# A change to a kernel

A Trainium2 kernel in raw Bass. Each change is traced through the code before it is run; then its result is given, and at the end why.

## The inputs

From the reference program:

~~~python
kernel_name = 'mk_dlrm_tower_d1_rec_r8_b8f143'
~~~

The reference program's inputs, by name, type and shape:

~~~text
dense_ctx: float32 [2048, 16]
ids: int32 [2048, 39]
tbl_0: float32 [1000, 32]
tbl_1: float32 [125000, 32]
tbl_2: float32 [12500, 32]
tbl_3: float32 [12500, 32]
tbl_4: float32 [1000, 32]
tbl_5: float32 [1250, 32]
tbl_6: float32 [1000, 32]
tbl_7: float32 [1000, 32]
tbl_8: float32 [12500, 32]
tbl_9: float32 [1000, 32]
tbl_10: float32 [1000, 32]
tbl_11: float32 [1000, 32]
tbl_12: float32 [1250, 32]
tbl_13: float32 [125000, 32]
tbl_14: float32 [1000, 32]
tbl_15: float32 [1000, 32]
tbl_16: float32 [125000, 32]
tbl_17: float32 [1250, 32]
tbl_18: float32 [125000, 32]
tbl_19: float32 [1250, 32]
tbl_20: float32 [1250, 32]
tbl_21: float32 [125000, 32]
tbl_22: float32 [125000, 32]
tbl_23: float32 [12500, 32]
tbl_24: float32 [1000, 32]
tbl_25: float32 [12500, 32]
tbl_26: float32 [1000, 32]
tbl_27: float32 [125000, 32]
tbl_28: float32 [1250, 32]
tbl_29: float32 [1000, 32]
tbl_30: float32 [1000, 32]
tbl_31: float32 [1000, 32]
tbl_32: float32 [1250, 32]
tbl_33: float32 [1000, 32]
tbl_34: float32 [1250, 32]
tbl_35: float32 [1250, 32]
tbl_36: float32 [1250, 32]
tbl_37: float32 [1000, 32]
tbl_38: float32 [12500, 32]
W_top1: float32 [757, 512]
b_top1: float32 [512]
W_top2: float32 [512, 256]
b_top2: float32 [256]
W_top3: float32 [256, 1]
L0_rec_w: float32 [32, 741, 32]
~~~

## The kernel

This version passes the check below.

~~~python
import numpy as np
import concourse.bass as bass
from concourse import mybir
from contextlib import ExitStack
P = 128
F = 39
D = 32
B = 2048
NB = 512
NT = B // NB
TPG = NB // P
C = P // D
NG = -(-F // C)
DENSE = 16
H1, H2 = 512, 256
PAIRS = F * (F - 1) // 2
HG, HOT = 7, 3
HP, HK = 125, 8
def fields_in(g):
    return min(C, F - C * g)
HOT_SLICES = {1: (0, (8, 10, 8, 8)), 2: (1, (8, 8, 8)), 7: (0, (10, 8, 8, 8)), 8: (0, (10, 8, 10, 10))}
HOT_CHUNKS = sorted(HOT_SLICES)
def gathered(g):
    return HOT_SLICES[g][0] if g in HOT_SLICES else fields_in(g)
def slices_of(g):
    return max(HOT_SLICES[g][1])
def slice_fields(g, k):
    return [x for x, n in enumerate(HOT_SLICES[g][1]) if n > k]
HOT_COLS = {}
HOT_ROWS = {}
HOT_FIELD_COLS = 0
HOT_TABLE_ROWS = 0
for g in HOT_CHUNKS:
    HOT_COLS[g] = HOT_FIELD_COLS
    HOT_FIELD_COLS += TPG * len(HOT_SLICES[g][1])
    for x, n in enumerate(HOT_SLICES[g][1]):
        HOT_ROWS[g, x] = HOT_TABLE_ROWS
        HOT_TABLE_ROWS += n
SLICES_PER_TILE = sum(slices_of(g) for g in HOT_CHUNKS)
UNITS = [(j // C, gi, j) for j in range(F) for gi in range(j // C + 1) if C * gi < j]
NU = len(UNITS)
FIRST = [min(u for u in range(NU) if UNITS[u][0] == g) for g in range(NG)] + [NU]
UPS = 2
NS = NU // UPS
UPB = 4
NBAT = NU // UPB
SPB = UPB // UPS
UPT = P // C
NZ = -(-(PAIRS + DENSE) // P)
def place_sums():
    free = [(t, v % 4, C * (v // 4)) for t in range(NZ) for v in range(UPT)
            if not (t == NZ - 1 and v % 4 == 0 and C * (v // 4) < DENSE)]
    places, rest = [], []
    for g, gi, j in UNITS:
        n = min(C, j - C * gi)
        rest = [r for r in rest if not free or r[0][0] == free[0][0]]
        fits = sorted((r for r in rest if r[1] >= n), key=lambda r: r[1]) if n < C else []
        if fits:
            (tile, quad, row), room = fits[0]
            rest.remove(fits[0])
        else:
            (tile, quad, row), room = free.pop(0), C
        places.append((tile, quad, row))
        if room > n:
            rest.append(((tile, quad, row + n), room - n))
    return places
PLACES = place_sums()
SELW = 2 * D - 1
ER = 4
PW = 8
NPW = NU // PW
WR = 6
ES = 3
OS = 3
PR = 4
XE = 4
PREPS = {0: (2,), 3: (3,), 11: (4,), 19: (5,), 27: (6,)}
PREP_UNITS = [(0, 8)] + [(8 + 32 * k, 40 + 32 * k) for k in range(6)]
BEGIN = ((1, (), range(10)), (0, (0,), ()), (2, (0,), range(8)))
FIRST_TILE = ((3, 0, 1, ()), (7, 0, None, (2, 2, 2, 3, 3, 3, 4, 4, 4, 4)), (4, 0, 6, ()), (8, 0, None, (7, 7, 7, 8, 8, 8, 9, 9, 9, 9)),
              (5, 0, 10, ()), (6, 0, 16, ()), (9, 0, 35, ()), (0, 1, 40, ()),
              (1, 1, None, (41, 41, 42, 42, 43, 43, 44, 44, 45, 45)), (2, 1, 46, (46, 46, 47, 47, 48, 48, 49, 49)))
OTHER_TILES = ((3, 0, 0, ()), (4, 0, 3, ()), (5, 0, 7, ()), (6, 0, 12, ()),
               (7, 0, None, (13, 14, 15, 16, 17, 18, 19, 19, 20, 20)), (8, 0, None, (21, 22, 23, 24, 25, 26, 27, 27, 28, 28)),
               (9, 0, 31, ()), (0, 1, 34, ()), (1, 1, None, (35, 36, 37, 38, 39, 40, 40, 41, 41, 42)),
               (2, 1, 43, (43, 44, 45, 46, 47, 48, 49, 49)))
def chunks_of_tile(t):
    return [x for x in (OTHER_TILES if t else FIRST_TILE) if t + x[1] < NT]
ORDER = [(0, g) for g, turn, slices in BEGIN] + [(t + nxt, g) for t in range(NT) for g, nxt, turn, slices in chunks_of_tile(t)]
POS = {c: n for n, c in enumerate(ORDER)}
GATHERED = [c for c in ORDER if gathered(c[1])]
GPOS = {c: n for n, c in enumerate(GATHERED)}
LOOKED = [c for c in ORDER if c[1] in HOT_SLICES]
LPOS = {c: n for n, c in enumerate(LOOKED)}
LOOK_BEFORE = {c: sum(slices_of(x[1]) for x in LOOKED[:n]) for n, c in enumerate(LOOKED)}
assert len(ORDER) == NT * NG == len(POS)
def rows_count(c):
    n = GPOS[c]
    return sum(16 * TPG * gathered(GATHERED[x][1]) for x in range(n % ER, n + 1, ER))
TURNS, TAKES, COMPLETE, INDICES, STACKS = {}, {}, {}, {}, {}
for t in range(NT):
    for g, nxt, turn, slices in chunks_of_tile(t):
        c = (t + nxt, g)
        if turn is not None:
            TURNS.setdefault(NBAT * t + turn, []).append(c)
        for k, b in enumerate(slices):
            TAKES.setdefault(NBAT * t + b, []).append((c, k))
        COMPLETE.setdefault(NBAT * t + max(slices or (turn,)), []).append(c)
        if slices:
            INDICES.setdefault(max(0, NBAT * t + slices[0] - 4), []).append(c)
for b, cs in COMPLETE.items():
    for c in cs:
        n = NG * c[0] + c[1] - ES
        free = NBAT * (n // NG) + (FIRST[n % NG + 1] - 1) // UPB + 1
        STACKS.setdefault(max(b + 2, free), []).append(c)
MLP = ([(1, m, k) for m in range(H1 // P) for k in range(NZ)]
       + [(2, m, k) for m in range(H2 // P) for k in range(H1 // P)]
       + [(3, 0, k) for k in range(H2 // P)])
LAYER_INPUTS = {1: NZ, 2: H1 // P, 3: H2 // P}
ITEM = {(1, m): m for m in range(H1 // P)} | {(2, m): H1 // P + m for m in range(H2 // P)} | {(3, 0): H1 // P + H2 // P}
NI = len(ITEM)
def spread_mlp(last):
    work = {}
    for b in range(3, 39 if last else 48):
        slices = sum(list(x[3]).count(b) for x in OTHER_TILES if not (last and x[1]))
        work[b] = 3 * slices + (2 if any(x[2] == b for x in OTHER_TILES) else 0)
    taken = []
    for n in range(len(MLP)):
        b = min(work, key=lambda b: (work[b], b))
        work[b] += 4
        taken.append(b)
    return sorted(taken)
MLP_AT = {last: spread_mlp(last) for last in (False, True)}
def mlp_pieces(batch, last):
    return [piece for piece, b in zip(MLP, MLP_AT[last]) if b == batch]
def ends_tile(tile):
    return max(u for u in range(NU) if PLACES[u][0] == tile)
OPENS = {u for u in range(NU) if PLACES[u][:2] not in [p[:2] for p in PLACES[:u]]}
CLOSES = {u for u in range(NU) if PLACES[u][:2] not in [p[:2] for p in PLACES[u + 1:]]}
OPENS_TILE = {u for u in OPENS if PLACES[u][0] not in [p[0] for p in PLACES[:u]]}
EARLY = {b: [(m, k) for m in range(2) for k in range(NZ - 1) if b == 40 + 5 * m + k] for b in range(40, NBAT)}
def tower(nc, tables, ids, hot_ids, hot_rows, dense, w, w1, b1, w2, b2, w3, sel_in, ident_in, y):
    F32, F32R, I32 = mybir.dt.float32, mybir.dt.float32r, mybir.dt.int32
    F16, BF16 = mybir.dt.float16, mybir.dt.bfloat16
    ALU, ACT = mybir.AluOpType, mybir.ActivationFunctionType
    with ExitStack() as ctx:
        def sb(name, shape, dt=F32):
            return ctx.enter_context(nc.sbuf_tensor(name, shape, dt))
        def sem(name):
            return ctx.enter_context(nc.semaphore(name))
        w4 = sb("w4", [P, WR, PW * P], F32R)
        eT = sb("eT", [P, NG + XE, NB])
        e_rows = sb("e_rows", [P, ER, TPG, P])
        parts = sb("parts", [P, 2, 2, NB], F32R)
        e4 = sb("e4", [P, ES, C, NB], F32R)
        prod = sb("prod", [P, PR, UPS, NB])
        zT = sb("zT", [P, 2, NZ, NB])
        h1 = sb("h1", [P, H1 // P, NB])
        w1s = sb("w1s", [P, NZ, H1])
        w2s = sb("w2s", [P, H1 // P, H2])
        w3s = sb("w3s", [P, H2 // P])
        b1s = sb("b1s", [P, H1 // P])
        b2s = sb("b2s", [P, H2 // P])
        tb = sb("tb", [P, 3, HOT_TABLE_ROWS * D], BF16)
        hot_idx = sb("hot_idx", [P, 2, C * NB], F16)
        one_hot = sb("one_hot", [P, OS, C * NB], BF16)
        idx = sb("idx", [P, NT, F * TPG], I32)
        ids16 = sb("ids16", [P, 2, P], F16)
        sel = sb("sel", [P, SELW])
        ident = sb("ident", [P, P])
        dense_g = sb("dense_g", [P, NT, TPG, DENSE])
        row8 = sb("row8", [P, HK])
        row10 = sb("row10", [P, 10])
        pause = sb("pause", [P, 512])
        h2 = zT[:, :, NZ - H2 // P:NZ, :]
        y_sb = h1[0:1, 0, :]
        zroom = zT[:, 1, :, :].rearrange("p k n -> p (k n)")
        hroom = h1[:, :, :].rearrange("p m n -> p (m n)")
        w_in_room = hroom[:, 0:2 * NB]
        w_hi_room = hroom[:, 2 * NB:4 * NB].bitcast(F32R)
        ids_f = prod[:, 0, :, :].rearrange("p u n -> p (u n)")[:, 0:NT * HOT_FIELD_COLS]
        def table_room(g):
            first, rows = HOT_ROWS[g, 0], sum(HOT_SLICES[g][1])
            if g == HOT_CHUNKS[-1]:
                first = 0
            return zroom[0:HP, first * D:(first + rows) * D]
        def table_part(g, part):
            first, rows = HOT_ROWS[g, 0], sum(HOT_SLICES[g][1])
            return tb[0:HP, part, first * D:(first + rows) * D]
        scratch = nc.dram_tensor("scratch", (NT, NG, C, 2, D, NB), F32, kind="Internal").ap()
        w_parts = nc.dram_tensor("w_parts", (2, D, NU * P), F32, kind="Internal").ap()
        hot16 = nc.dram_tensor("hot16", (NT * HOT_FIELD_COLS, P), F16, kind="Internal").ap()
        u_ps = ctx.enter_context(nc.psum_tensor("u_ps", [P, 2, UPS, NB], F32))
        z_ps = ctx.enter_context(nc.psum_tensor("z_ps", [P, 2, NB], F32))
        t_ps = ctx.enter_context(nc.psum_tensor("t_ps", [P, NB], F32))
        m_ps = ctx.enter_context(nc.psum_tensor("m_ps", [P, NB], F32))
        end_ps = [m_ps[:, :], t_ps[:, :], u_ps[:, 0, 0, :], u_ps[:, 0, 1, :],
                  u_ps[:, 1, 0, :], u_ps[:, 1, 1, :], z_ps[:, 0, :]]
        s_idx = sem("s_idx")
        s_ident = sem("s_ident")
        s_row8 = sem("s_row8")
        s_sel = sem("s_sel")
        s_dense = sem("s_dense")
        s_mlpw = sem("s_mlpw")
        s_idf = sem("s_idf")
        s_idt = sem("s_idt")
        s_id16 = sem("s_id16")
        s_hot16 = sem("s_hot16")
        s_row = sem("s_row")
        s_table = [sem(f"s_table{g}") for g in HOT_CHUNKS]
        s_thi = sem("s_thi")
        s_tres = sem("s_tres")
        s_tmid = sem("s_tmid")
        s_tlo = sem("s_tlo")
        s_wraw = sem("s_wraw")
        s_whi = sem("s_whi")
        s_wlo = sem("s_wlo")
        s_wout = sem("s_wout")
        s_w4 = [sem(f"s_w4{r}") for r in range(WR)]
        s_rows = [sem(f"s_rows{r}") for r in range(ER)]
        s_tp = sem("s_tp")
        s_eh = sem("s_eh")
        s_et = sem("s_et")
        s_el = sem("s_el")
        s_scr = [sem(f"s_scr{r}") for r in range(2)]
        s_e4 = [sem(f"s_e4{r}") for r in range(ES)]
        s_pad = sem("s_pad")
        s_hidx = [sem(f"s_hidx{r}") for r in range(2)]
        s_hot = sem("s_hot")
        s_look = sem("s_look")
        s_u = sem("s_u")
        s_mul = sem("s_mul")
        s_red = sem("s_red")
        s_zc = sem("s_zc")
        s_m = sem("s_m")
        s_mc = sem("s_mc")
        s_y = sem("s_y")
        s_pause = sem("s_pause")
        def chunk_no(t, g):
            return NG * t + g
        def e_slot(t, g):
            return NG + g if t % 2 and g < XE else g
        def step_after(t, g):
            return NS * t + -(-FIRST[g + 1] // UPS)
        block = ctx.enter_context(nc.Block())
        @block.gpsimd
        def _(pool):
            pool.wait_ge(s_idx, 16)
            paused = 0
            for c in GATHERED:
                t, g = c
                r = GPOS[c] % ER
                if GPOS[c] >= ER:
                    pool.wait_ge(s_tp, GPOS[c] - ER + 1)
                for q in range(gathered(g)):
                    f = C * g + q
                    for n in range(TPG):
                        pool.indirect_dma_start(
                            e_rows[:, r, n, D * q:D * q + D], None, tables[f],
                            bass.IndirectOffsetOnAxis(ap=idx[:, t, f * TPG + n:f * TPG + n + 1], axis=0),
                        ).then_inc(s_rows[r], 16)
                        if GPOS[c] > 1:
                            if paused:
                                pool.wait_ge(s_pause, paused)
                            nc.gpsimd.memset(pause[:, :], 0.0).then_inc(s_pause, 1)
                            paused += 1
        @block.sync
        def _(sp):
            def load_weights(k):
                a, b = PREP_UNITS[k]
                n = (b - a) * D
                if k > 0:
                    sp.wait_ge(s_wout, 32 * k)
                sp.dma_start(w_in_room[:, 0:n], w[:, a * P:b * P].rearrange("a (s n) -> a s n", s=C)).then_inc(s_wraw, 16)
            def store_weights(k):
                a, b = PREP_UNITS[k]
                n = (b - a) * D
                sp.wait_ge(s_whi, k + 1)
                sp.dma_start(w_parts[0][:, a * P:b * P].rearrange("a (s n) -> a s n", s=C),
                             w_hi_room[:, 0:n].bitcast(F32)).then_inc(s_wout, 16)
                sp.wait_ge(s_wlo, k + 1)
                sp.dma_start(w_parts[1][:, a * P:b * P].rearrange("a (s n) -> a s n", s=C),
                             w_in_room[:, 0:n]).then_inc(s_wout, 16)
            def bring_piece(t, p):
                n = NPW * t + p
                if n >= NPW * NT:
                    return
                if t == 0:
                    prep = [k for k, (a, b) in enumerate(PREP_UNITS) if a <= PW * p < b][0]
                    sp.wait_ge(s_wout, 32 * (prep + 1))
                if n >= WR:
                    sp.wait_ge(s_u, (n - WR + 1) * PW // UPS)
                for r in range(4):
                    sp.dma_start(w4[D * r:D * r + D, n % WR, :].bitcast(F32),
                                 w_parts[r // 2][:, PW * P * p:PW * P * (p + 1)]).then_inc(s_w4[n % WR], 16)
            def load_table(g):
                if g == HOT_CHUNKS[-1]:
                    sp.wait_ge(s_tlo, 2)
                room = table_room(g)
                for x, n in enumerate(HOT_SLICES[g][1]):
                    at = HOT_ROWS[g, x] - HOT_ROWS[g, 0]
                    sp.dma_start(room[:, at * D:(at + n) * D], tables[C * g + HOT_SLICES[g][0] + x].rearrange("(p k) c -> p (k c)", k=n)
                                 ).then_inc(s_table[HOT_CHUNKS.index(g)], 16)
            def load_hot_indices(c):
                t, g = c
                n = LPOS[c]
                if n >= 2:
                    before = LOOKED[n - 2]
                    sp.wait_ge(s_hot, LOOK_BEFORE[before] + slices_of(before[1]))
                cols = len(HOT_SLICES[g][1]) * TPG
                first = t * HOT_FIELD_COLS + HOT_COLS[g]
                src = hot16[first:first + cols, :].rearrange("(o c) p -> o (c p)", o=1).broadcast_to([HP, cols * P])
                sp.dma_start(hot_idx[0:HP, n % 2, 0:cols * P], src).then_inc(s_hidx[n % 2], 16)
            def store_parts(c):
                t, g = c
                n = POS[c]
                rows = D * fields_in(g)
                here = scratch[t, g, 0:fields_in(g)]
                sp.wait_ge(s_eh, n + 1)
                sp.dma_start(here[:, 0], parts[0:rows, n % 2, 0, :].bitcast(F32)).then_inc(s_scr[n % 2], 16)
                sp.wait_ge(s_el, n + 1)
                sp.dma_start(here[:, 1], parts[0:rows, n % 2, 1, :].bitcast(F32)).then_inc(s_scr[n % 2], 16)
            def stack_chunk(c):
                t, g = c
                n = chunk_no(t, g)
                nj = fields_in(g)
                if n >= ES:
                    sp.wait_ge(s_u, step_after((n - ES) // NG, (n - ES) % NG))
                sp.wait_ge(s_scr[POS[c] % 2], 32 * (POS[c] // 2 + 1))
                for r in range(2):
                    sp.dma_start(e4[2 * D * r:2 * D * (r + 1), n % ES, 0:nj, :].bitcast(F32),
                                 scratch[t, g, 0:nj].rearrange("j h a n -> (h a) j n")).then_inc(s_e4[n % ES], 16)
            sp.dma_start(idx[:, :, :], ids.rearrange("t p n -> p t n")).then_inc(s_idx, 16)
            sp.dma_start(ident[:, :], ident_in).then_inc(s_ident, 16)
            load_table(1)
            load_weights(0)
            sp.dma_start(row8[:, :], hot_rows).then_inc(s_row8, 16)
            sp.wait_ge(s_id16, 1)
            for half in range(2):
                rows = NT * HOT_FIELD_COLS // 2
                sp.dma_start(hot16[half * rows:(half + 1) * rows, :], ids16[0:rows, half, :]).then_inc(s_hot16, 16)
            load_table(2)
            sp.wait_ge(s_hot16, 32)
            load_hot_indices((0, 1))
            load_hot_indices((0, 2))
            sp.dma_start(sel[:, :], sel_in).then_inc(s_sel, 16)
            load_table(7)
            sp.dma_start(dense_g[:, :, :, :], dense.rearrange("t p n d -> p t (n d)").rearrange("p t (n d) -> p t n d", d=DENSE)).then_inc(s_dense, 16)
            store_weights(0)
            load_weights(1)
            bring_piece(0, 0)
            store_parts((0, 1))
            stack_chunk((0, 1))
            store_weights(1)
            load_weights(2)
            store_parts((0, 0))
            stack_chunk((0, 0))
            for p in range(1, 5):
                bring_piece(0, p)
            load_table(8)
            store_parts((0, 2))
            stack_chunk((0, 2))
            for dst, src in ((w1s[:, :, :], w1), (w2s[:, :, :], w2), (w3s[:, :], w3), (b1s[:, :], b1), (b2s[:, :], b2)):
                sp.dma_start(dst, src).then_inc(s_mlpw, 16)
            for t in range(NT):
                for b in range(NBAT):
                    if t == 0 and b in PREPS:
                        for k in PREPS[b]:
                            store_weights(k)
                            if k + 1 < len(PREP_UNITS):
                                load_weights(k + 1)
                    for c in COMPLETE.get(NBAT * t + b - 1, ()):
                        store_parts(c)
                    for c in STACKS.get(NBAT * t + b, ()):
                        stack_chunk(c)
                    if b * UPB % PW == 0:
                        p = b * UPB // PW + WR - 1
                        bring_piece(t + p // NPW, p % NPW)
                    for c in INDICES.get(NBAT * t + b, ()):
                        load_hot_indices(c)
        @block.tensor
        def _(pe):
            def transpose_ids():
                pe.wait_ge(s_idf, 1)
                pe.wait_ge(s_ident, 16)
                rows = NT * HOT_FIELD_COLS // 2
                for half in range(2):
                    last = nc.tensor.transpose(m_ps[0:rows, half * P:half * P + P], ids_f[:, half * rows:(half + 1) * rows], ident[:, :])
                last.then_inc(s_idt, 1)
            def turn(c):
                pe.wait_ge(s_rows[GPOS[c] % ER], rows_count(c))
                if POS[c] > 0:
                    pe.wait_ge(s_et, POS[c])
                n = D * gathered(c[1])
                for b in range(TPG):
                    last = nc.tensor.transpose(t_ps[0:n, b * P:b * P + P], e_rows[:, GPOS[c] % ER, b, 0:n], ident[:, :])
                last.then_inc(s_tp, 1)
            def look_up(c, k):
                t, g = c
                if k == 0 and POS[c] > 0:
                    pe.wait_ge(s_et, POS[c])
                if k == 0 and t == 0:
                    pe.wait_ge(s_tlo, HOT_CHUNKS.index(g) + 1)
                n = LOOK_BEFORE[c] + k
                pe.wait_ge(s_hot, n + 1)
                q0, sizes = HOT_SLICES[g]
                for part in range(3):
                    for here, x in enumerate(slice_fields(g, k)):
                        col = (HOT_ROWS[g, x] + k) * D
                        last = nc.tensor.matmul(t_ps[D * (q0 + x):D * (q0 + x + 1), :], tb[0:HP, part, col:col + D],
                                                one_hot[0:HP, n % OS, here * NB:(here + 1) * NB],
                                                start=k == 0 and part == 0, stop=k == sizes[x] - 1 and part == 2,
                                                skip_group_check=True)
                last.then_inc(s_look, 1)
            def interact(t, n):
                s = NS * t + n
                if s >= 2:
                    pe.wait_ge(s_mul, s - 1)
                slots = [e_slot(t, UNITS[UPS * n + i][1]) for i in range(UPS)]
                for i in range(UPS):
                    u = UPS * n + i
                    g, gi, j = UNITS[u]
                    if u in FIRST:
                        c = chunk_no(t, g)
                        pe.wait_ge(s_e4[c % ES], 32 * (c // ES + 1))
                    if u % PW == 0:
                        p = NPW * t + u // PW
                        pe.wait_ge(s_w4[p % WR], 64 * (p // WR + 1))
                    place = i if slots[0] <= slots[1] else 1 - i
                    p = NPW * t + u // PW
                    last = nc.tensor.matmul(u_ps[:, s % 2, place, :], w4[:, p % WR, (u % PW) * P:(u % PW + 1) * P],
                                            e4[:, chunk_no(t, g) % ES, j - C * g, :], start=True, stop=True)
                last.then_inc(s_u, 1)
            def add_dense(t):
                bank = (NZ * t + NZ - 1) % 2
                pe.wait_ge(s_dense, 16)
                for b in range(TPG):
                    nc.tensor.matmul(z_ps[0:DENSE, bank, b * P:b * P + P], dense_g[:, t, b, :],
                                     ident[:, :], start=False, stop=False, skip_group_check=True)
            def reduce(t, batch):
                pe.wait_ge(s_mul, NS * t + SPB * (batch + 1))
                if batch == NBAT - 1:
                    add_dense(t)
                for n in range(SPB * batch, SPB * (batch + 1)):
                    slots = [e_slot(t, UNITS[UPS * n + i][1]) for i in range(UPS)]
                    for i in range(UPS):
                        u = UPS * n + i
                        tile, quad, row = PLACES[u]
                        z = NZ * t + tile
                        if u in OPENS_TILE and z >= 2:
                            pe.wait_ge(s_zc, z - 1)
                        place = i if slots[0] <= slots[1] else 1 - i
                        last = nc.tensor.matmul(z_ps[D * quad:D * quad + D, z % 2, :],
                                                sel[:, D - 1 - row:2 * D - 1 - row], prod[:, (NS * t + n) % PR, place, :],
                                                start=u in OPENS, stop=u in CLOSES, skip_group_check=True)
                    last.then_inc(s_red, 1)
            def mlp_piece(t, layer, m, k):
                if (layer, m, k) == (1, 0, 0):
                    pe.wait_ge(s_mlpw, 16 * 5)
                    pe.wait_ge(s_zc, NZ * (t + 1))
                elif k == 0:
                    pe.wait_ge(s_mc, NI * t + ITEM[layer, m])
                stop = k == LAYER_INPUTS[layer] - 1
                if layer == 1:
                    last = nc.tensor.matmul(m_ps[:, :], w1s[:, k, m * P:m * P + P], zT[:, t % 2, k, :], start=k == 0, stop=stop)
                elif layer == 2:
                    last = nc.tensor.matmul(m_ps[:, :], w2s[:, k, m * P:m * P + P], h1[:, k, :], start=k == 0, stop=stop)
                else:
                    last = nc.tensor.matmul(m_ps[0:1, :], w3s[:, k:k + 1], h2[:, t % 2, k, :], start=k == 0, stop=stop)
                if stop:
                    last.then_inc(s_m, 1)
            def early_piece(t, m, k):
                if (m, k) == (0, 0):
                    pe.wait_ge(s_mc, NI * t)
                if (m, k) == (1, 0):
                    pe.wait_ge(s_et, len(ORDER))
                pe.wait_ge(s_zc, NZ * t + k + 1)
                nc.tensor.matmul(end_ps[m], w1s[:, k, m * P:m * P + P], zT[:, t % 2, k, :], start=k == 0, stop=False)
            def finish(t):
                pe.wait_ge(s_mul, NS * (t + 1))
                for m in (2, 3):
                    for k in range(NZ - 1):
                        if k == NZ - 2:
                            pe.wait_ge(s_zc, NZ * t + NZ - 1)
                        nc.tensor.matmul(end_ps[m], w1s[:, k, m * P:m * P + P], zT[:, t % 2, k, :], start=k == 0, stop=False)
                reduce(t, NBAT - 1)
                pe.wait_ge(s_zc, NZ * (t + 1))
                for m in range(H1 // P):
                    nc.tensor.matmul(end_ps[m], w1s[:, NZ - 1, m * P:m * P + P], zT[:, t % 2, NZ - 1, :],
                                     start=False, stop=True).then_inc(s_m, 1)
                for k in range(H1 // P):
                    pe.wait_ge(s_mc, NI * t + k + 1)
                    for m in range(H2 // P):
                        last = nc.tensor.matmul(end_ps[ITEM[2, m]], w2s[:, k, m * P:m * P + P], h1[:, k, :],
                                                start=k == 0, stop=k == H1 // P - 1)
                        if k == H1 // P - 1:
                            last.then_inc(s_m, 1)
                for k in range(H2 // P):
                    pe.wait_ge(s_mc, NI * t + ITEM[2, k] + 1)
                    last = nc.tensor.matmul(end_ps[ITEM[3, 0]][0:1, :], w3s[:, k:k + 1], h2[:, t % 2, k, :],
                                            start=k == 0, stop=k == H2 // P - 1)
                last.then_inc(s_m, 1)
            transpose_ids()
            for g, turned, slices in BEGIN:
                if turned:
                    turn((0, g))
                for k in slices:
                    look_up((0, g), k)
            pe.wait_ge(s_sel, 16)
            for t in range(NT):
                for b in range(NBAT):
                    for x in range(SPB):
                        interact(t, SPB * b + x)
                    if t:
                        for piece in mlp_pieces(b, t == NT - 1):
                            mlp_piece(t - 1, *piece)
                    if b:
                        reduce(t, b - 1)
                    elif t:
                        reduce(t - 1, NBAT - 1)
                    for c in TURNS.get(NBAT * t + b, ()):
                        turn(c)
                    for c, k in TAKES.get(NBAT * t + b, ()):
                        look_up(c, k)
                    if t == NT - 1:
                        for m, k in EARLY.get(b, ()):
                            early_piece(t, m, k)
            finish(NT - 1)
        @block.scalar
        def _(act):
            def take_chunk(c):
                t, g = c
                n = POS[c]
                rows = D * fields_in(g)
                if n >= 2:
                    act.wait_ge(s_scr[n % 2], 32 * (n // 2))
                if g in HOT_SLICES:
                    act.wait_ge(s_look, LOOK_BEFORE[c] + slices_of(g))
                else:
                    act.wait_ge(s_tp, GPOS[c] + 1)
                nc.scalar.copy(parts[0:rows, n % 2, 0, :], t_ps[0:rows, :]).then_inc(s_eh, 1)
                before = t - 2 if g < XE else t - 1
                if before >= 0:
                    act.wait_ge(s_mul, NS * (before + 1))
                nc.scalar.copy(eT[0:rows, e_slot(t, g), :], t_ps[0:rows, :]).then_inc(s_et, 1)
            def weights_high(k):
                a, b = PREP_UNITS[k]
                n = (b - a) * D
                act.wait_ge(s_wraw, 16 * (k + 1))
                nc.scalar.copy(w_hi_room[:, 0:n], w_in_room[:, 0:n]).then_inc(s_whi, 1)
            def table_high(g):
                n = HOT_CHUNKS.index(g)
                act.wait_ge(s_table[n], 16 * len(HOT_SLICES[g][1]))
                nc.scalar.copy(table_part(g, 0), table_room(g)).then_inc(s_thi, 1)
            def table_middle(g):
                act.wait_ge(s_tres, HOT_CHUNKS.index(g) + 1)
                nc.scalar.copy(table_part(g, 1), table_room(g)).then_inc(s_tmid, 1)
            def take_z(t, tile):
                z = NZ * t + tile
                act.wait_ge(s_red, NS * t + ends_tile(tile) // UPS + 1)
                nc.scalar.copy(zT[:, t % 2, tile, :], z_ps[:, z % 2, :]).then_inc(s_zc, 1)
            def take_mlp(t, layer, m, src):
                act.wait_ge(s_m, NI * t + ITEM[layer, m] + 1)
                if layer == 1:
                    if m == 0 and t > 0:
                        act.wait_ge(s_y, 16 * t)
                    nc.scalar.activation(h1[:, m, :], src, ACT.Relu, bias=b1s[:, m:m + 1]).then_inc(s_mc, 1)
                elif layer == 2:
                    nc.scalar.activation(h2[:, t % 2, m, :], src, ACT.Relu, bias=b2s[:, m:m + 1]).then_inc(s_mc, 1)
                else:
                    nc.scalar.copy(y_sb, src[0:1, :]).then_inc(s_mc, 1)
                    act.wait_ge(s_mc, NI * (t + 1))
                    act.dma_start(y[t:t + 1, :], y_sb).then_inc(s_y, 16)
            act.wait_ge(s_idx, 16)
            f = ids_f.rearrange("p (t n) -> p t n", t=NT)
            for g in HOT_CHUNKS:
                first = (C * g + HOT_SLICES[g][0]) * TPG
                n = len(HOT_SLICES[g][1]) * TPG
                last = nc.scalar.copy(f[:, :, HOT_COLS[g]:HOT_COLS[g] + n], idx[:, :, first:first + n])
            last.then_inc(s_idf, 1)
            act.wait_ge(s_idt, 1)
            rows = NT * HOT_FIELD_COLS // 2
            nc.scalar.copy(ids16[0:rows, :, :].rearrange("r h p -> r (h p)"), m_ps[0:rows, 0:2 * P]).then_inc(s_id16, 1)
            table_high(1)
            table_middle(1)
            weights_high(0)
            table_high(2)
            table_middle(2)
            take_chunk((0, 1))
            weights_high(1)
            take_chunk((0, 0))
            table_high(7)
            table_middle(7)
            take_chunk((0, 2))
            table_high(8)
            table_middle(8)
            for t in range(NT):
                for b in range(NBAT):
                    if t == 0 and b in PREPS:
                        for k in PREPS[b]:
                            weights_high(k)
                    if t:
                        for layer, m, k in mlp_pieces(b, t == NT - 1):
                            if k == LAYER_INPUTS[layer] - 1:
                                take_mlp(t - 1, layer, m, m_ps[:, :])
                    for tile in range(NZ):
                        done = ends_tile(tile) // UPB + 1
                        if done == b:
                            take_z(t, tile)
                        elif t and done == NBAT and b == 0:
                            take_z(t - 1, tile)
                    for c in COMPLETE.get(NBAT * t + b, ()):
                        take_chunk(c)
            t = NT - 1
            take_z(t, NZ - 1)
            for layer, m in ITEM:
                take_mlp(t, layer, m, end_ps[ITEM[layer, m]])
            act.wait_ge(s_y, 16 * NT)
        @block.vector
        def _(dve):
            def split_chunk(c):
                t, g = c
                n = POS[c]
                rows = D * fields_in(g)
                dve.wait_ge(s_et, n + 1)
                nc.vector.tensor_tensor(parts[0:rows, n % 2, 1, :], eT[0:rows, e_slot(t, g), :],
                                        parts[0:rows, n % 2, 0, :].bitcast(F32), ALU.subtract).then_inc(s_el, 1)
            def weights_low(k):
                a, b = PREP_UNITS[k]
                n = (b - a) * D
                dve.wait_ge(s_whi, k + 1)
                nc.vector.tensor_tensor(w_in_room[:, 0:n].bitcast(F32R), w_in_room[:, 0:n], w_hi_room[:, 0:n].bitcast(F32),
                                        ALU.subtract).then_inc(s_wlo, 1)
            def table_rest(g):
                dve.wait_ge(s_thi, HOT_CHUNKS.index(g) + 1)
                nc.vector.tensor_tensor(table_room(g), table_room(g), table_part(g, 0), ALU.subtract).then_inc(s_tres, 1)
            def table_low(g):
                dve.wait_ge(s_tmid, HOT_CHUNKS.index(g) + 1)
                nc.vector.tensor_tensor(table_part(g, 2), table_room(g), table_part(g, 1), ALU.subtract).then_inc(s_tlo, 1)
            def one_hot_slice(c, k):
                t, g = c
                n = LOOK_BEFORE[c] + k
                if k == 0:
                    dve.wait_ge(s_hidx[LPOS[c] % 2], 16 * (LPOS[c] // 2 + 1))
                if n >= OS:
                    dve.wait_ge(s_look, n - OS + 1)
                fields = slice_fields(g, k)
                for tall in (False, True):
                    here = [(i, x) for i, x in enumerate(fields) if (HOT_SLICES[g][1][x] > HK) == tall]
                    for a, (i, x) in enumerate(here):
                        if a and here[a - 1][1] == x - 1:
                            continue
                        run = 1
                        while a + run < len(here) and here[a + run][1] == x + run:
                            run += 1
                        last = nc.vector.tensor_scalar(one_hot[0:HP, n % OS, i * NB:(i + run) * NB],
                                                       hot_idx[0:HP, LPOS[c] % 2, x * NB:(x + run) * NB],
                                                       (row10 if tall else row8)[0:HP, k:k + 1], None, ALU.is_equal)
                last.then_inc(s_hot, 1)
            def multiply(t, n):
                s = NS * t + n
                dve.wait_ge(s_u, s + 1)
                if s >= PR:
                    dve.wait_ge(s_red, s - PR + 1)
                a, b = sorted(e_slot(t, UNITS[UPS * n + i][1]) for i in range(UPS))
                e = eT[:, a:b + 1:b - a, :] if a != b else eT[:, a:a + 1, :].broadcast_to([P, UPS, NB])
                nc.vector.tensor_tensor(prod[:, s % PR, :, :], u_ps[:, s % 2, :, :], e, ALU.mult).then_inc(s_mul, 1)
            nc.vector.memset(eT[D * fields_in(NG - 1):P, NG - 1, :], 0.0).then_inc(s_pad, 1)
            dve.wait_ge(s_row8, 16)
            for k in range(10):
                nc.vector.tensor_scalar(row10[:, k:k + 1], row8[:, 0:1], 1.25, float(k), ALU.mult, ALU.add).then_inc(s_row, 1)
            table_rest(1)
            table_low(1)
            dve.wait_ge(s_pad, 1)
            dve.wait_ge(s_row, 10)
            for k in range(slices_of(1)):
                one_hot_slice((0, 1), k)
            weights_low(0)
            table_rest(2)
            table_low(2)
            split_chunk((0, 1))
            weights_low(1)
            for k in range(OS):
                one_hot_slice((0, 2), k)
            split_chunk((0, 0))
            for k in range(OS, slices_of(2)):
                one_hot_slice((0, 2), k)
            table_rest(7)
            table_low(7)
            split_chunk((0, 2))
            table_rest(8)
            table_low(8)
            for t in range(NT):
                for b in range(NBAT):
                    if t == 0 and b in PREPS:
                        for k in PREPS[b]:
                            weights_low(k)
                    for x in range(SPB):
                        multiply(t, SPB * b + x)
                    for c in COMPLETE.get(NBAT * t + b - 1, ()):
                        split_chunk(c)
                    for c, k in TAKES.get(NBAT * t + b + 1, ()):
                        one_hot_slice(c, k)
def kernel(**inputs):
    import numpy as _np
    import concourse.bacc as _bacc
    from concourse import mybir as _mybir
    from concourse.bass_utils import run_bass_kernel_spmd as _run
    nc = _bacc.Bacc("TRN2", target_bir_lowering=False, num_devices=1)
    arrays = {}
    def give(name, a):
        a = _np.ascontiguousarray(a)
        arrays[f"in_{name}_dram"] = a
        return nc.dram_tensor(f"in_{name}_dram", a.shape, _mybir.dt.from_np(a.dtype), kind="ExternalInput").ap()
    tables = [give(f"tbl_{f}", inputs[f"tbl_{f}"]) for f in range(F)]
    ids = _np.asarray(inputs["ids"])
    ids_in = give("ids", ids.reshape(NT, TPG, P, F).transpose(0, 2, 3, 1).reshape(NT, P, F * TPG))
    hot_fields = slice(C * HG + C - HOT, C * HG + C)
    hot_ids = give("hot_ids", ids[:, hot_fields].reshape(NT, NB, HOT).transpose(0, 2, 1))
    hot_rows = give("hot_rows", (_np.arange(P)[:, None] * HK + _np.arange(HK)).astype(_np.float32))
    dense = _np.asarray(inputs["dense_ctx"]).reshape(NT, TPG, P, DENSE).transpose(0, 2, 1, 3)
    dense_in = give("dense", dense)
    w = _np.asarray(inputs["L0_rec_w"])
    w1 = _np.asarray(inputs["W_top1"])
    w_units = _np.zeros((D, NU, C, D), w.dtype)
    w1_rows = _np.zeros((NZ * P, H1), w1.dtype)
    for u, (g, gi, j) in enumerate(UNITS):
        tile, quad, row = PLACES[u]
        for q in range(min(C, j - C * gi)):
            i = C * gi + q
            pair = i * F - i * (i + 1) // 2 + j - i - 1
            w_units[:, u, q, :] = w[:, pair, :]
            w1_rows[tile * P + D * quad + row + q] = w1[pair]
    w1_rows[(NZ - 1) * P:(NZ - 1) * P + DENSE] = w1[PAIRS:]
    w_in = give("w", w_units.reshape(D, NU * P))
    w1_in = give("w1", w1_rows.reshape(NZ, P, H1).transpose(1, 0, 2))
    w2_in = give("w2", _np.asarray(inputs["W_top2"]).reshape(H1 // P, P, H2).transpose(1, 0, 2))
    w3_in = give("w3", _np.asarray(inputs["W_top3"]).reshape(H2 // P, P).T)
    b1_in = give("b1", _np.asarray(inputs["b_top1"]).reshape(H1 // P, P).T)
    b2_in = give("b2", _np.asarray(inputs["b_top2"]).reshape(H2 // P, P).T)
    sel = _np.zeros((P, SELW), _np.float32)
    for p in range(P):
        sel[p, D - 1 + p // D] = 1.0
    sel_in = give("sel", sel)
    ident_in = give("ident", _np.eye(P, dtype=_np.float32))
    y = nc.dram_tensor("out_y_dram", (NT, NB), _mybir.dt.float32, kind="ExternalOutput").ap()
    tower(nc, tables, ids_in, hot_ids, hot_rows, dense_in, w_in, w1_in, b1_in, w2_in, b2_in, w3_in, sel_in, ident_in, y)
    r = _run(nc, [arrays], core_ids=[0])
    return r.results[0]["out_y_dram"].reshape(B, 1)
~~~

## The check

Each version is built for the chip and then run in the instruction-level simulator with its race detector on. The run must end, and the outputs must be finite and agree with the reference within bounds. A version can fail by a data race, a semaphore race, a deadlock, NaN or inf, wrong values, a read of memory that it has not written, or a refusal by the build. The simulator fills memory that was never written with NaN and refuses most reads of bytes that still belong to an earlier tile.

## Change 1, to the kernel above

~~~diff
--- before.py
+++ after.py
@@ -171,7 +171,6 @@
         dense_g = sb("dense_g", [P, NT, TPG, DENSE])
         row8 = sb("row8", [P, HK])
         row10 = sb("row10", [P, 10])
-        pause = sb("pause", [P, 512])
         h2 = zT[:, :, NZ - H2 // P:NZ, :]
         y_sb = h1[0:1, 0, :]
         zroom = zT[:, 1, :, :].rearrange("p k n -> p (k n)")
@@ -235,7 +234,6 @@
         s_m = sem("s_m")
         s_mc = sem("s_mc")
         s_y = sem("s_y")
-        s_pause = sem("s_pause")
         def chunk_no(t, g):
             return NG * t + g
         def e_slot(t, g):
@@ -246,7 +244,7 @@
         @block.gpsimd
         def _(pool):
             pool.wait_ge(s_idx, 16)
-            paused = 0
+            issued = -64
             for c in GATHERED:
                 t, g = c
                 r = GPOS[c] % ER
@@ -255,15 +253,13 @@
                 for q in range(gathered(g)):
                     f = C * g + q
                     for n in range(TPG):
+                        issued += 1
+                        if issued > 0:
+                            pool.wait_ge(s_mul, issued)
                         pool.indirect_dma_start(
                             e_rows[:, r, n, D * q:D * q + D], None, tables[f],
                             bass.IndirectOffsetOnAxis(ap=idx[:, t, f * TPG + n:f * TPG + n + 1], axis=0),
                         ).then_inc(s_rows[r], 16)
-                        if GPOS[c] > 1:
-                            if paused:
-                                pool.wait_ge(s_pause, paused)
-                            nc.gpsimd.memset(pause[:, :], 0.0).then_inc(s_pause, 1)
-                            paused += 1
         @block.sync
         def _(sp):
             def load_weights(k):
~~~

### Trace

1. The diff by hunk.
 - Hunk 1 removes SBUF tensor `pause` `[P, 512]`, fp32.
 - Hunk 2 removes semaphore `s_pause`.
 - Hunk 3 replaces `paused = 0` with `issued = -64` on the Pool queue.
 - Hunk 4 adds, before every gather, `issued += 1` and, when positive, `pool.wait_ge(s_mul, issued)`. It removes the memset of `pause`, its increment and its wait.

2. Hunks 1 and 2: does any other line use the removed names? `pause` appeared only in the Pool memset, and `s_pause` only in that memset's increment and wait. No data passed through either, and SBUF use falls by 2 KiB per partition. This closes.

3. Which ordering left with the removed block? The wait on `s_pause` ordered one memset after the previous one. It never waited for a gather, since gathers increment `s_rows[r]`. The gather's own guards remain: `pool.wait_ge(s_idx, 16)` for `idx`, and `pool.wait_ge(s_tp, GPOS[c] - ER + 1)` for slot reuse.

4. Slot reuse by hand. `GATHERED` begins (0,0), (0,2), (0,3), (0,4), (0,5), with `GPOS` 0 to 4. Chunk (0,5) reuses slot 0 and waits `s_tp >= 1`, which the transposes of (0,0) raise after `pe.wait_ge(s_rows[0], 256)`. Thus the 16 earlier gathers into slot 0 have landed and been read. For (0,6), `s_tp >= 2` covers slot 1 likewise. Increments on one `s_rows[r]` from two chunks never mix, because the second chunk starts only after the first's full count was met. The Trainium skill's warning about an intermediate DMA count is respected: `rows_count` is the full sum.

5. Is `s_mul` sound for a new waiter? Only `multiply` increments it, on the Vector queue, by 1 per instruction. The ScalarE/VectorE queues are strict FIFO by the Trainium skill's PSUM page, so threshold k names the k-th multiply. Nothing clears it, and a late Pool wait still passes. No race on the semaphore.

6. Totals. Gathered fields per tile are 4 (g=0), 1 (g=2), 16 (g=3 to 6) and 3 (g=9): 24 fields, 96 gathers, 384 over four tiles. `NU` is 4·(1+…+9)+2·10 = 200, so `NS` = 100, `NBAT` = 50 and `s_mul` ends at 400. The last gather waits for 384−64 = 320, which is reachable.

7. Can a gather wait for a multiply that needs that gather? A turn at batch B follows interactions through step 2B+1 and `reduce` through step 2B−1, so multiplies can reach 2B+2. Tile 0:
 - (0,4) ends at gather 52: no wait.
 - (0,5) ends at 68, needs 4; turn at batch 10 allows 22.
 - (0,6) ends at 84, needs 20; batch 16 allows 34.
 - (0,9) ends at 96, needs 32; batch 35 allows 72.
 - (1,0) ends at 112, needs 48; batch 40 allows 82.
 - (1,2) ends at 116, needs 52; batch 46 allows 94.

8. A middle tile. (1,3) ends at 132, needs 68 at batch 50, where 102 is allowed. (1,4) needs 84 at 53. (1,5) needs 100 at 57, allowed 116. (1,6) ends at 180, needs 116 at batch 62, allowed 126: the smallest margin, 10. (1,9) needs 128 at 81; (2,0) needs 144 at 84. Each later tile adds 96 to the need and 100 to the allowance, so the margin grows: (3,6) needs 308 at batch 162, allowed 326; (3,9) needs 320 at 181.

9. Can the Vector queue stall before those multiplies? `multiply` waits `s_u` and `s_red >= s - 3`, both satisfied through step 2B+1 by step 7. Between batches stand `split_chunk` for `COMPLETE` of b−1 and `one_hot_slice` for b+1. With margins of at least ten multiplies, or five batches, the needed ones precede the blocked turn's own split. The look-ups they await precede that turn on the tensor queue or belong to slices not yet required. The Scalar and Sync work behind them concerns completed chunks. The cycle closes nowhere.

10. Startup: up to 64 gathers may now issue without pacing, but (0,5) stops at 52 until `s_tp >= 1`. At 128 rows each, the skill's 16 KiB-per-partition descriptor carveout gives no printed per-gather limit that decides against this; the old memset waited for no gather either.

11. Forecast: the riskiest new access is the wait before chunk (1,6), at 116, closed by `turn` at batch 62, which follows interactions through step 125. Data guards are intact, so a pass is expected; the residual risk is an overlooked wait cycle or a descriptor limit.

Verdict before the run: it passes the check (chance of passing: 91 in 100).

### Result

The version passed the check. It also gave the right result on a Trainium2 chip.

## Why change 1 passed

A near version deadlocked:

~~~text
DeadlockException: Deadlock detected!
simulate(): machine quiescent with 9 timeline(s) still parked — deadlock:
  Core 0: ACT waits for PE, PE waits for PL, PL waits for DVE, DVE waits for ACT.
  Core 0: ACT is stuck at I-7039 (TensorCopy, kernel.py:537): s_tp (Sem133) is 4 and must be >= 5. PE I-3104 (Matmult, kernel.py:392) would add 1, but comes 4 instructions after I-3100, where PE is stuck; 23 more instructions would add to it.
  Core 0: PE is stuck at I-3100 (EventSemaphore, just before kernel.py:392): s_rows0 (Sem129) is 480 and must be >= 512. PL I-277 (DMACopy, kernel.py:259) would add 16, but comes 1 instruction after I-276, where PL is stuck; 65 more instructions would add to it.
[cut]
~~~

From that version to this one:

~~~diff
--- before.py
+++ after.py
@@ -245,5 +245,5 @@
         def _(pool):
             pool.wait_ge(s_idx, 16)
-            issued = -44
+            issued = -64
             for c in GATHERED:
                 t, g = c
~~~

The new wait is safe only if every `pool.wait_ge(s_mul, issued)` asks for a multiply that can finish before the tensor queue needs that gather.

At batch B, `turn` stands after interactions through step 2B+1, so at most 2B+2 multiplies can precede it. The deciding line is `issued = -64`. Chunk (0,5) ends at gather 68 and asks for 4 where batch 10 allows 22. Chunk (1,6) is tightest: gather 180 asks for 116 where batch 62 allows 126.

The near version has `issued = -44`, so (0,5) needs up to 24. Gather 66 asks for 22 and passes, while gather 67 asks for 23. That leaves 30 gathers landed in slot 0: 16 of (0,0) and 14 of (0,5). This is the message's `s_rows0` at 480 of 512, with PL one instruction short of the DMA. ACT, in `take_chunk`, then needs `s_tp` 5.

DVE most likely waits for ACT at `weights_low(4)` of batch 11, whose `s_whi` comes from `weights_high(4)` behind the stuck ACT copy; the cut message does not name it. This rule comes from the code's queue order and counts, and the message confirms it.

The trace in hindsight. Steps 7 and 8 decided it: recounted, their needs and allowances hold, including the smallest margin of 10 at (1,6).

Step 9 is false by omission: "Between batches stand `split_chunk` for `COMPLETE` of b−1 and `one_hot_slice` for b+1". At batches 0, 3, 11, 19 and 27 of tile 0, `weights_low` also stands before the multiplies and waits for ACT. The sentence "The Scalar and Sync work behind them concerns completed chunks" leaves out `weights_high` and the weight loads in the same way. Neither omission spoils the result: every waiting chunk needs multiplies only through a batch at least five before its turn, so each `weights_high` they depend on stands on the ACT queue before that chunk's `take_chunk`. For instance (0,9), turned at batch 35, needs multiplies through batch 15, and the last weight preparation before them is that of batch 11.

Step 10 left the per-gather descriptor demand open, with no deciding line printed; the run on the chip gave the right result with this pacing.

To carry over. When one queue is paced by another's progress count, compare each paced item's threshold with the count reachable before its first consumer, taking every chunk and all work queued between, since an offset changed by 20 here turns a pass into a cycle.
